# A change to a kernel

A Trainium2 kernel in Tile for eight cores. Each change is traced through the code before it is run; then its result is given, and at the end why.

## The kernel

This version passes the check below.

~~~python
from concourse import bass, mybir
F32 = mybir.dt.float32
F16 = mybir.dt.float16
BF16 = mybir.dt.bfloat16
I32 = mybir.dt.int32
U32 = mybir.dt.uint32
ACT = mybir.ActivationFunctionType
OP = mybir.AluOpType
ENG = mybir.EngineType
C = 288
KT = 3
KR = 96
NH = 16
HD = 18
NE = 4
HID = 1152
HT = 9
SHIFT = 40.0
SM = HD ** -0.5
GRP = ((0, 6), (6, 6), (12, 4))
GOF = {h: (g, h - h0) for g, (h0, n) in enumerate(GRP) for h in range(h0, h0 + n)}
def input_shard_spec():
    return {"x": ("core_a", None, None), "cond_1152": ("core_a", None)}
def kernel(tc, ins, outs):
    nc = tc.nc
    out = outs[0]
    x, cond = ins["x"], ins["cond_1152"]
    w_ad, b_ad = ins["L0_cond_w_adaln"], ins["L0_cond_b_adaln"]
    w_qkv, b_qkv = ins["L0_cond_w_qkv"], ins["L0_cond_b_qkv"]
    w_pr, b_pr = ins["L0_cond_w_proj"], ins["L0_cond_b_proj"]
    w_gt = ins["L0_cond_w_gate"]
    w1, b1 = ins["L0_cond_w1"], ins["L0_cond_b1"]
    w2, b2 = ins["L0_cond_w2"], ins["L0_cond_b2"]
    def row(ap1d):
        return ap1d.rearrange("(o n) -> o n", o=1)
    def kr(t):
        return 97 if t == 0 else 96
    with (
        tc.sbuf_pool(name="cst", bufs=1) as cst,
        tc.sbuf_pool(name="wk", bufs=2) as wk,
        tc.sbuf_pool(name="pp", bufs=6) as pp,
        tc.psum_pool(name="ps", bufs=2) as ps,
        tc.manual_schedule(engines={ENG.PE, ENG.Activation, ENG.DVE, ENG.Pool, ENG.SP}),
    ):
        def work(name="w"):
            return ps.tile([128, 512], F32, name=name, tag="w", bufs=3)
        pid = nc.sync.partition_id()
        xs = cst.tile([128, 4, 2, C], BF16, name="xs")
        xr = x.rearrange("o t c -> (o t) c")
        for j in range(4):
            off = ((pid + j) % 4) * 256
            nc.sync.dma_start(
                out=xs[:, j], in_=xr[bass.ds(off, 256), :].rearrange("(p i) c -> p i c", p=128)
            )
        ccol = cst.tile([96, KT], BF16, name="ccol")
        nc.scalar.dma_start(out=ccol[:], in_=cond.rearrange("o (t k) -> k (o t)", k=96))
        wad = cst.tile([97, KT, 6 * C], BF16, name="wad")
        wadv = w_ad.rearrange("(t k) n -> k t n", k=KR)
        nc.scalar.dma_start(out=wad[0:96, :, 0 : 2 * C], in_=wadv[:, :, 0 : 2 * C])
        wq = cst.tile([97, KT, 3 * C], BF16, name="wq")
        wqv = w_qkv.rearrange("(t k) n -> k t n", k=KR)
        nc.scalar.dma_start(out=wq[0:96, :, 0 : 2 * C], in_=wqv[:, :, 0 : 2 * C])
        nshift = cst.tile([128, 1], F32, name="nshift")
        nc.vector.memset(nshift[:], -SHIFT)
        ident = cst.tile([128, 128], F16, name="ident")
        nc.gpsimd.memset(ident[:], 1.0)
        nc.gpsimd.affine_select(
            out=ident[:], in_=ident[:], compare_op=OP.is_equal, fill=0.0, base=0,
            pattern=[[-1, 128]], channel_multiplier=1,
        )
        mask = cst.tile([108, 6], F32, name="mask")
        nc.gpsimd.memset(mask[:], 1.0)
        nc.gpsimd.affine_select(
            out=mask[:], in_=mask[:], compare_op=OP.is_ge, fill=0.0, base=0,
            pattern=[[-HD, 6]], channel_multiplier=1,
        )
        nc.gpsimd.affine_select(
            out=mask[:], in_=mask[:], compare_op=OP.is_ge, fill=0.0, base=HD - 1,
            pattern=[[HD, 6]], channel_multiplier=-1,
        )
        nc.gpsimd.dma_start(out=wad[96:97, 0, :], in_=row(b_ad))
        nc.gpsimd.dma_start(out=wq[96:97, 0, :], in_=row(b_qkv))
        nc.scalar.dma_start(out=wq[0:96, :, 2 * C : 3 * C], in_=wqv[:, :, 2 * C : 3 * C])
        nc.sync.dma_start(out=wad[0:96, :, 2 * C : 6 * C], in_=wadv[:, :, 2 * C : 6 * C])
        wp = cst.tile([97, KT, C], BF16, name="wp")
        nc.sync.dma_start(out=wp[0:96], in_=w_pr.rearrange("(t k) n -> k t n", k=KR))
        wg = cst.tile([96, KT, NE], BF16, name="wg")
        w1s = [cst.tile([97, KT, HID], BF16, name=f"w1_{e}") for e in range(NE)]
        w2s = [cst.tile([128, HT, C], BF16, name=f"w2_{e}") for e in range(NE)]
        b2s = cst.tile([1, NE, C], BF16, name="b2s")
        nc.sync.dma_start(out=wg[:], in_=w_gt.rearrange("(t k) n -> k t n", k=KR))
        for e in range(NE):
            nc.sync.dma_start(out=w1s[e][0:96], in_=w1[e].rearrange("(t k) n -> k t n", k=KR))
        for e in range(NE):
            nc.sync.dma_start(out=w2s[e][:], in_=w2[e].rearrange("(p j) n -> p j n", p=128))
        ones1 = cst.tile([1, 128], BF16, name="ones1")
        nc.vector.memset(ones1[:], 1.0)
        scol = cst.tile([97, KT, 128], F16, name="scol")
        nc.vector.memset(scol[96:97, 0, :], 1.0)
        hT = [cst.tile([97, KT, 256], F16, name=f"hT{j}") for j in range(4)]
        xnT = [cst.tile([97, KT, 128], F16, name=f"xnT{i}") for i in range(2)]
        aT = [cst.tile([97, KT, 128], F16, name=f"aT{i}") for i in range(2)]
        v_sb = [cst.tile([128, NH, HD + 1], F16, name=f"v{tt}") for tt in range(8)]
        iota4 = cst.tile([128, NE], F32, name="iota4")
        for j in range(4):
            nc.vector.memset(hT[j][96:97, 0, :], 1.0)
        zz = cst.tile([128, NH * (HD + 1)], F16, name="zz")
        nc.vector.memset(zz[:], 0.0)
        def late_consts():
            for tt in range(8):
                nc.gpsimd.memset(v_sb[tt][:, :, HD : HD + 1], 1.0)
            nc.gpsimd.dma_start(out=wp[96:97, 0, :], in_=row(b_pr))
            for i in range(2):
                nc.gpsimd.memset(xnT[i][96:97, 0, :], 1.0)
                nc.gpsimd.memset(aT[i][96:97, 0, :], 1.0)
            for e in range(NE):
                nc.gpsimd.memset(iota4[:, e : e + 1], float(e))
            for e in range(NE):
                nc.gpsimd.dma_start(out=w1s[e][96:97, 0, :], in_=b1[e : e + 1, :])
            nc.gpsimd.dma_start(out=b2s[:], in_=b2.rearrange("(o e) n -> o e n", o=1))
        modc = cst.tile([96, 4, KT], F32, name="modc")
        scc = cst.tile([97, KT], F16, name="scc")
        nc.vector.memset(scc[96:97], 1.0)
        def silu():
            sth = wk.tile([96, KT], F32, name="sth")
            nc.scalar.activation(out=sth[:], in_=ccol[:], func=ACT.Tanh, scale=0.5)
            sth2 = wk.tile([96, KT], F32, name="sth2")
            nc.vector.tensor_scalar(out=sth2[:], in0=sth[:], scalar1=0.5, scalar2=0.5, op0=OP.mult, op1=OP.add)
            nc.vector.tensor_mul(out=scc[0:96], in0=sth2[:], in1=ccol[:])
        def mod_cols(parts, slot, name):
            pm = work(name)
            n = len(parts)
            for a, part in enumerate(parts):
                for ch in range(KT):
                    for t in range(KT):
                        c0 = part * C + ch * 96
                        nc.tensor.matmul(
                            pm[0:96, a * KT + ch : a * KT + ch + 1],
                            lhsT=wad[0 : kr(t), t, c0 : c0 + 96], rhs=scc[0 : kr(t), t : t + 1],
                            start=(t == 0), stop=(t == KT - 1),
                        )
            nc.vector.tensor_copy(out=modc[:, slot : slot + n], in_=pm[0:96, 0 : n * KT].rearrange("p (a t) -> p a t", a=n))
            nc.vector.tensor_scalar_add(out=modc[:, slot + 1], in0=modc[:, slot + 1], scalar1=1.0)
        half = cst.tile([128, 2], F32, name="half")
        nc.vector.memset(half[:], -0.5)
        euler = cst.tile([128, 1], F32, name="euler")
        nc.vector.memset(euler[:], 2.718281828459045)
        def rsqrt(y, v):
            nc.gpsimd.tensor_scalar(out=y, in0=v, scalar1=1e-6, scalar2=None, op0=OP.add)
            nc.gpsimd.tensor_tensor(out=y, in0=y, in1=half[:, 0 : y.shape[1]], op=OP.pow)
        xhs = {}
        def ln_stats(j):
            mv = wk.tile([128, 2, 2], F32, name=f"mv{j}", tag="mv")
            for i in range(2):
                st = wk.tile([128, 6], F32, name=f"st{j}{i}", tag="st")
                nc.vector.bn_stats(out=st[:], in_=xs[:, j, i])
                nc.vector.bn_aggr(out=mv[:, i], in_=st[:])
            y = wk.tile([128, 2], F32, name=f"rs{j}", tag="rs")
            rsqrt(y[:], mv[:, :, 1])
            xh = wk.tile([128, 2, C], F16, name=f"xh{j}", tag="xh")
            for i in range(2):
                eng = nc.vector if j == 0 else nc.gpsimd
                eng.tensor_scalar(out=xh[:, i], in0=xs[:, j, i], scalar1=mv[:, i, 0:1], scalar2=y[:, i : i + 1], op0=OP.subtract, op1=OP.mult)
            xhs[j] = xh
        pts = {}
        def ln_trans(j):
            xh = xhs[j]
            pt = ps.tile([96, KT, 256], F16, name=f"pt{j}", tag="w", bufs=3)
            for t in range(KT):
                for i in range(2):
                    nc.tensor.transpose(pt[:, t, i * 128 : (i + 1) * 128], xh[:, i, t * 96 : (t + 1) * 96], ident[:])
            pts[j] = pt
        def ln_mod(j):
            pt = pts[j]
            for t in range(KT):
                o = hT[j][0:96, t]
                if j == 0 and t != 1:
                    nc.scalar.activation(out=o, in_=pt[:, t], func=ACT.Identity, scale=modc[:, 1, t : t + 1], bias=modc[:, 0, t : t + 1])
                else:
                    nc.vector.tensor_scalar(out=o, in0=pt[:, t], scalar1=modc[:, 1, t : t + 1], scalar2=modc[:, 0, t : t + 1], op0=OP.mult, op1=OP.add)
        kT = [cst.tile([108, 3, 256], F16, name=f"kT{j}") for j in range(4)]
        qs = cst.tile([108, 3, 128], F16, name="qs")
        qbd = [[cst.tile([108, n, 128], F16, name=f"qbd{i}{g}") for g, (h0, n) in enumerate(GRP)] for i in range(2)]
        def qk_mm(base, g, j, dst):
            h0, n = GRP[g]
            c0 = base + h0 * HD
            for t in range(KT):
                nc.tensor.matmul(dst, lhsT=wq[0 : kr(t), t, c0 : c0 + n * HD], rhs=hT[j][0 : kr(t), t], start=(t == 0), stop=(t == KT - 1))
        def q_group(g):
            h0, n = GRP[g]
            m = n * HD
            pq = work(f"pq{g}")
            qk_mm(0, g, 0, pq[0:m, 0:256])
            src = pq[0:m, 0:128].unsqueeze(1)
            nc.vector.tensor_mul(
                out=qbd[0][g][0:m, 0:4], in0=src.broadcast_to([m, 4, 128]),
                in1=mask[0:m, 0:4].unsqueeze(2).broadcast_to([m, 4, 128]),
            )
            for h in range(4, n):
                if g == 0:
                    nc.scalar.activation(out=qbd[0][g][0:m, h], in_=pq[0:m, 0:128], func=ACT.Copy, scale=mask[0:m, h : h + 1])
                else:
                    nc.vector.tensor_scalar(out=qbd[0][g][0:m, h], in0=pq[0:m, 0:128], scalar1=mask[0:m, h : h + 1], scalar2=None, op0=OP.mult)
            nc.vector.tensor_copy(out=qs[0:m, g], in_=pq[0:m, 128:256])
        def q_late(g):
            h0, n = GRP[g]
            m = n * HD
            for h in range(n):
                nc.gpsimd.tensor_scalar(out=qbd[1][g][0:m, h], in0=qs[0:m, g], scalar1=mask[0:m, h : h + 1], scalar2=None, op0=OP.mult)
        def k_groups(gs, j):
            pk = work(f"pk{gs[0]}{j}")
            for a, g in enumerate(gs):
                m = GRP[g][1] * HD
                qk_mm(C, g, j, pk[0:m, a * 256 : a * 256 + 256])
            m = GRP[gs[0]][1] * HD
            nc.vector.tensor_copy(out=kT[j][0:m, gs[0] : gs[0] + len(gs)], in_=pk[0:m, 0 : 256 * len(gs)].rearrange("p (a n) -> p a n", n=256))
        def v_tile(tt):
            j, i = divmod(tt, 2)
            pv = work(f"pv{tt}")
            for t in range(KT):
                nc.tensor.matmul(pv[:, 0:C], lhsT=hT[j][0 : kr(t), t, i * 128 : (i + 1) * 128], rhs=wq[0 : kr(t), t, 2 * C : 3 * C], start=(t == 0), stop=(t == KT - 1))
            nc.vector.tensor_copy(out=v_sb[tt][:, :, 0:HD], in_=pv[:, 0:C].rearrange("p (h d) -> p h d", h=NH))
        gbc = cst.tile([128, 2, C], F32, name="gbc")
        wpg = cst.tile([97, KT, C], F16, name="wpg")
        def mod_rows(a, part):
            pg = work(f"pg{a}")
            for t in range(KT):
                nc.tensor.matmul(pg[:, 0:C], lhsT=scol[0 : kr(t), t], rhs=wad[0 : kr(t), t, part * C : (part + 1) * C], start=(t == 0), stop=(t == KT - 1))
            nc.vector.tensor_copy(out=gbc[:, a], in_=pg[:, 0:C])
        def scale_wp():
            for t in range(KT):
                nc.gpsimd.tensor_mul(out=wpg[0 : kr(t), t], in0=wp[0 : kr(t), t], in1=gbc[0 : kr(t), 0])
        tiles = [(i, h, kt) for i in range(2) for c in range(4) for g in range(3) for kt in (2 * c, 2 * c + 1)
                 for h in range(GRP[g][0], GRP[g][0] + GRP[g][1])]
        NU = len(tiles) // 8
        s_t, p_t = {}, {}
        def scores(u):
            s = ps.tile([128, 2, 4, 128], F32, name=f"s{u}", tag="s", bufs=2)
            tl = tiles[u * 8 : u * 8 + 8]
            for bk in range(2):
                b = tl[bk * 4 : bk * 4 + 4]
                a = 0
                while a < 4:
                    i, h, kt = b[a]
                    g, hl = GOF[h]
                    n = 1
                    while a + n < 4 and b[a + n][2] == kt and GOF[b[a + n][1]][0] == g and b[a + n][1] == h + n:
                        n += 1
                    m = GRP[g][1] * HD
                    nc.tensor.matmul(
                        s[:, bk, a : a + n].rearrange("p a q -> p (a q)"),
                        lhsT=kT[kt // 2][0:m, g, (kt % 2) * 128 : (kt % 2) * 128 + 128],
                        rhs=qbd[i][g][0:m, hl : hl + n].rearrange("p a q -> p (a q)"),
                        start=True, stop=True,
                    )
                    a += n
            s_t[u] = s
        def expu(u):
            p = pp.tile([128, 8, 128], BF16, name=f"p{u}", tag="p")
            nc.scalar.activation(out=p[:], in_=s_t.pop(u)[:].rearrange("p b a q -> p (b a) q"), func=ACT.Exp, scale=SM, bias=nshift[:])
            p_t[u] = p
        po = {}
        def zero_mm(dst, start):
            nc.tensor.matmul(dst[:].rearrange("p h d -> p (h d)"), lhsT=zz[:, 0:128], rhs=zz[:], start=start, stop=not start)
        def pvu(u):
            p = p_t.pop(u)
            for a, (i, h, kt) in enumerate(tiles[u * 8 : u * 8 + 8]):
                first = i not in po
                if first:
                    po[i] = ps.tile([128, NH, HD + 1], F32, name=f"po{i}", tag="o", bufs=1)
                    zero_mm(po[i], True)
                nc.tensor.matmul(po[i][:, h], lhsT=p[:, a], rhs=v_sb[kt][:, h], start=False, stop=False)
            if (h, kt) == (NH - 1, 7):
                zero_mm(po[i], False)
        x1 = cst.tile([128, 2, C], F32, name="x1")
        cw = cst.tile([128, 2, NE], F32, name="cw")
        st8 = {}
        def norm_o(i):
            rl = wk.tile([128, NH], F32, name=f"rl{i}", tag="rl")
            nc.vector.reciprocal(out=rl[:], in_=po[i][:, :, HD])
            at = wk.tile([128, C], F16, name=f"at{i}", tag="at")
            nc.vector.tensor_mul(
                out=at[:].rearrange("p (h d) -> p h d", h=NH), in0=po[i][:, :, 0:HD],
                in1=rl[:].unsqueeze(2).broadcast_to([128, NH, HD]),
            )
            st8["at", i] = at
        def at_T(i):
            pt = ps.tile([96, KT, 128], F16, name=f"pat{i}", tag="w", bufs=3)
            for t in range(KT):
                nc.tensor.transpose(pt[:, t], st8["at", i][:, t * 96 : (t + 1) * 96], ident[:])
            nc.vector.tensor_copy(out=aT[i][0:96], in_=pt[:])
        def proj(i):
            pj = work(f"pj{i}")
            for t in range(KT):
                nc.tensor.matmul(pj[:, 0:C], lhsT=aT[i][0 : kr(t), t], rhs=wpg[0 : kr(t), t], start=(t == 0), stop=(t == KT - 1))
            nc.vector.tensor_add(out=x1[:, i], in0=pj[:, 0:C], in1=xs[:, 0, i])
            st = wk.tile([128, 6], F32, name=f"st2{i}", tag="st")
            nc.vector.bn_stats(out=st[:], in_=x1[:, i])
            mv = wk.tile([128, 2], F32, name=f"mv2{i}", tag="mv2")
            nc.vector.bn_aggr(out=mv[:], in_=st[:])
            y = wk.tile([128, 1], F32, name=f"y2{i}", tag="y2")
            rsqrt(y[:], mv[:, 1:2])
            xh = wk.tile([128, C], F16, name=f"xh2{i}", tag="xh2")
            nc.vector.tensor_scalar(out=xh[:], in0=x1[:, i], scalar1=mv[:, 0:1], scalar2=y[:], op0=OP.subtract, op1=OP.mult)
            st8["xh", i] = xh
        def xn_T(i):
            pt = ps.tile([96, KT, 128], F16, name=f"pt2{i}", tag="w", bufs=3)
            for t in range(KT):
                nc.tensor.transpose(pt[:, t], st8["xh", i][:, t * 96 : (t + 1) * 96], ident[:])
            for t in range(KT):
                nc.vector.tensor_scalar(out=xnT[i][0:96, t], in0=pt[:, t], scalar1=modc[:, 3, t : t + 1], scalar2=modc[:, 2, t : t + 1], op0=OP.mult, op1=OP.add)
        def gate_mm(i):
            pg = work(f"pgt{i}")
            for t in range(KT):
                nc.tensor.matmul(pg[:, 0:NE], lhsT=xnT[i][0:96, t], rhs=wg[:, t], start=(t == 0), stop=(t == KT - 1))
            lg = wk.tile([128, 8], F32, name=f"lg{i}", tag="lg")
            nc.vector.memset(lg[:], -3.0e38)
            nc.vector.tensor_copy(out=lg[:, 0:NE], in_=pg[:, 0:NE])
            m8 = wk.tile([128, 8], F32, name=f"m8{i}", tag="m8")
            nc.vector.max(out=m8[:], in_=lg[:])
            ix = wk.tile([128, 8], U32, name=f"ix{i}", tag="ix")
            nc.vector.max_index(out=ix[:], in_max=m8[:], in_values=lg[:])
            d = wk.tile([128, 1], F32, name=f"d{i}", tag="d")
            nc.vector.tensor_sub(out=d[:], in0=m8[:, 1:2], in1=m8[:, 0:1])
            ex = wk.tile([128, 1], F32, name=f"ex{i}", tag="ex")
            nc.gpsimd.tensor_tensor(out=ex[:], in0=euler[:], in1=d[:], op=OP.pow)
            ixf = wk.tile([128, 2], F32, name=f"ixf{i}", tag="ixf")
            nc.vector.tensor_copy(out=ixf[:], in_=ix[:, 0:2])
            st8["g", i] = (ixf, ex)
        def gate_fin(i):
            ixf, ex = st8["g", i]
            w = wk.tile([128, 2], F32, name=f"gw{i}", tag="gw")
            nc.vector.tensor_scalar(out=w[:, 0:1], in0=ex[:], scalar1=1.0, scalar2=None, op0=OP.add)
            nc.vector.reciprocal(out=w[:, 0:1], in_=w[:, 0:1])
            nc.vector.tensor_mul(out=w[:, 1:2], in0=w[:, 0:1], in1=ex[:])
            m0 = wk.tile([128, NE], F32, name=f"gm{i}", tag="gm")
            nc.vector.tensor_scalar(out=m0[:], in0=iota4[:], scalar1=ixf[:, 0:1], scalar2=w[:, 0:1], op0=OP.is_equal, op1=OP.mult)
            nc.vector.tensor_scalar(out=cw[:, i], in0=iota4[:], scalar1=ixf[:, 1:2], scalar2=w[:, 1:2], op0=OP.is_equal, op1=OP.mult)
            nc.vector.tensor_add(out=cw[:, i], in0=cw[:, i], in1=m0[:])
        pre = [cst.tile([128, 4, 128], F16, name=f"pre{b}") for b in range(9)]
        hm = [[cst.tile([128, HT, 128], F16, name=f"hm{i}{e}") for e in range(NE)] for i in range(2)]
        def w1_block(i, f0, n):
            pw = work(f"pw{i}_{f0}")
            for u in range(n):
                e, ht = divmod(f0 + u, HT)
                for t in range(KT):
                    nc.tensor.matmul(
                        pw[:, u * 128 : (u + 1) * 128],
                        lhsT=w1s[e][0 : kr(t), t, ht : HID : HT], rhs=xnT[i][0 : kr(t), t],
                        start=(t == 0), stop=(t == KT - 1),
                    )
            return pw[:, 0 : n * 128].rearrange("p (u q) -> p u q", u=n)
        acc = cst.tile([128, 2, C], F32, name="acc")
        t1 = cst.tile([128, 2, C], F32, name="t1")
        ob = cst.tile([128, 2, C], BF16, name="ob")
        def gelu(dst_i, f0, n, src):
            a = 0
            while a < n:
                e, ht = divmod(f0 + a, HT)
                m = min(n - a, HT - ht)
                nc.scalar.activation(out=hm[dst_i][e][:, ht : ht + m], in_=src[:, a : a + m], func=ACT.Gelu_apprx_tanh)
                a += m
        def w2_expert(i, e):
            pw = work(f"pw2{i}{e}")
            nc.tensor.matmul(pw[:, 0:C], lhsT=ones1[:], rhs=b2s[:, e], start=True, stop=False)
            for ht in range(HT):
                nc.tensor.matmul(pw[:, 0:C], lhsT=hm[i][e][:, ht], rhs=w2s[e][:, ht], start=False, stop=(ht == HT - 1))
            nc.vector.scalar_tensor_tensor(out=t1[:, i], in0=pw[:, 0:C], scalar=cw[:, i, e : e + 1], in1=gbc[:, 1], op0=OP.mult, op1=OP.mult)
            if e < NE - 1:
                nc.vector.tensor_add(out=acc[:, i], in0=t1[:, i], in1=(x1 if e == 0 else acc)[:, i])
            else:
                nc.vector.tensor_add(out=ob[:, i], in0=t1[:, i], in1=acc[:, i])
        silu()
        mod_cols([0, 1], 0, "pm1")
        ln_stats(0)
        ln_trans(0)
        ln_mod(0)
        q_group(0)
        k_groups((0, 1), 0)
        late_consts()
        scores(0)
        ln_stats(1)
        q_group(1)
        ln_trans(1)
        ln_mod(1)
        nc.vector.tensor_copy(out=scol[0:96], in_=scc[0:96].unsqueeze(2).broadcast_to([96, KT, 128]))
        def w1A(b):
            src = w1_block(0, 4 * b, 4)
            nc.vector.tensor_copy(out=pre[b][:], in_=src)
        hooks = {u: [] for u in range(NU)}
        hooks[0] = [lambda: q_group(2), lambda: k_groups((2,), 0)]
        hooks[1] = [lambda: v_tile(0), lambda: v_tile(1)]
        for c in (1, 2, 3):
            b = 4 * (c - 1)
            if c > 1:
                hooks[b].insert(0, lambda c=c: ln_trans(c))
                hooks[b].insert(1, lambda c=c: ln_mod(c))
            hooks[b + 1].append(lambda c=c: k_groups((0, 1), c))
            if c < 3:
                hooks[b + 1].append(lambda c=c: ln_stats(c + 1))
            hooks[b + 2].append(lambda c=c: k_groups((2,), c))
            hooks[b + 2].append(lambda c=c: v_tile(2 * c))
            hooks[b + 3].append(lambda c=c: v_tile(2 * c + 1))
        hooks[12] += [lambda: mod_cols([3, 4], 2, "pm2"), lambda: q_late(0)]
        hooks[13] += [lambda: mod_rows(0, 2), lambda: q_late(1), lambda: q_late(2), scale_wp]
        hooks[14] += [lambda: mod_rows(1, 5)]
        hooks[15] += [lambda: norm_o(0)]
        hooks[17] += [lambda: at_T(0)]
        hooks[18] += [lambda: proj(0)]
        hooks[21] += [lambda: xn_T(0)]
        hooks[22] += [lambda: gate_mm(0)]
        hooks[24] += [lambda: gate_fin(0)]
        for b in range(9):
            hooks[23 + b].append(lambda b=b: w1A(b))
        npv = 0
        for u in range(NU):
            if u == 0:
                scores(1)
            expu(u)
            if u + 2 < NU:
                scores(u + 2)
            while npv <= (u - 2 if u < 10 else u):
                pvu(npv)
                npv += 1
            for f in hooks[u]:
                f()
        norm_o(1)
        for b in range(9):
            gelu(0, 4 * b, 4, pre[b][:])
            if b == 1:
                at_T(1)
            if b == 2:
                proj(1)
            if b == 3:
                w2_expert(0, 0)
            if b == 5:
                w2_expert(0, 1)
            if b == 6:
                xn_T(1)
                gate_mm(1)
        w2_expert(0, 2)
        w2_expert(0, 3)
        for b in range(9):
            gelu(1, 4 * b, 4, w1_block(1, 4 * b, 4))
            if b == 4:
                w2_expert(1, 0)
            if b == 6:
                w2_expert(1, 1)
            if b == 3:
                gate_fin(1)
        w2_expert(1, 2)
        w2_expert(1, 3)
        every = cst.tile([128, 8, 2, C], BF16, name="every")
        with tc.collective(replica_groups=[list(range(8))], shared_outs=[every[:]], sems=1) as cc:
            (recv,) = cc.sems
            inc = cc.remote_dma_broadcast_einops(
                every[:].rearrange("p r i c -> p r (i c)"), ob[:].rearrange("p i c -> p (i c)"),
                remote_sem=recv, repeat="R p f -> S p R f",
            )
            cc.wait_inc(recv, inc, acquire=[every[:]])
        nc.sync.dma_start(
            out=out.rearrange("b t c -> (b t) c").rearrange("(r p i) c -> p r i c", r=8, p=128), in_=every[:]
        )
~~~

## The check

Each version is built for the chip and then run in the instruction-level simulator with its race detector on. The run must end, and the outputs must be finite and agree with the reference within bounds. A version can fail by a data race, a semaphore race, a deadlock, NaN or inf, wrong values, a read of memory that it has not written, or a refusal by the build. The simulator fills memory that was never written with NaN and refuses most reads of bytes that still belong to an earlier tile. Tile gives a tile its slot at its first write; tiles of one tag take their slots in the order in which the code first writes them, while other ready work may be reordered; a deadlock over slots is found when the kernel is built. The race detector takes semaphore waits and drains, with what follows from them, as order. Queue order serves between TensorE's matmuls and transposes, except in the row-tile case below; on another engine it does not order a compute instruction's write after an earlier compute instruction's read, whatever the distance. It also counts as data races, when nothing orders them, two engines on one PSUM bank and 32-partition quadrant, reads included; two matmuls from different row tiles of one tiling mode into one bank and quadrant; and two Pool instructions in which different Q7 cores both read or both write the same 16 partitions, the cores being counted from each operand's start partition. A wait on an engine's compute instruction covers its earlier compute instructions. Most reads of SBUF or PSUM bytes last written under another tensor's name are refused, padding included.

## Change 1, to the kernel above

~~~diff
--- before.py
+++ after.py
@@ -20,7 +20,7 @@
 GRP = ((0, 6), (6, 6), (12, 4))
 GOF = {h: (g, h - h0) for g, (h0, n) in enumerate(GRP) for h in range(h0, h0 + n)}
 def input_shard_spec():
-    return {"x": ("core_a", None, None), "cond_1152": ("core_a", None)}
+    return {"x": ("core_a", ("core_b", "hbm"), None), "cond_1152": ("core_a", None)}
 def kernel(tc, ins, outs):
     nc = tc.nc
     out = outs[0]
@@ -43,23 +43,29 @@
         tc.manual_schedule(engines={ENG.PE, ENG.Activation, ENG.DVE, ENG.Pool, ENG.SP}),
     ):
         def work(name="w"):
-            return ps.tile([128, 512], F32, name=name, tag="w", bufs=3)
-        pid = nc.sync.partition_id()
-        xs = cst.tile([128, 4, 2, C], BF16, name="xs")
-        xr = x.rearrange("o t c -> (o t) c")
-        for j in range(4):
-            off = ((pid + j) % 4) * 256
-            nc.sync.dma_start(
-                out=xs[:, j], in_=xr[bass.ds(off, 256), :].rearrange("(p i) c -> p i c", p=128)
-            )
+            return ps.tile([128, 512], F32, name=name, tag="w", bufs=2)
+        xs = cst.tile([128, 2, C], BF16, name="xs")
+        nc.sync.dma_start(out=xs[:], in_=x.rearrange("o (p i) c -> p (o i) c", p=128))
         ccol = cst.tile([96, KT], BF16, name="ccol")
         nc.scalar.dma_start(out=ccol[:], in_=cond.rearrange("o (t k) -> k (o t)", k=96))
         wad = cst.tile([97, KT, 6 * C], BF16, name="wad")
         wadv = w_ad.rearrange("(t k) n -> k t n", k=KR)
         nc.scalar.dma_start(out=wad[0:96, :, 0 : 2 * C], in_=wadv[:, :, 0 : 2 * C])
+        nc.scalar.dma_start(out=wad[96:97, 0, :], in_=row(b_ad))
         wq = cst.tile([97, KT, 3 * C], BF16, name="wq")
-        wqv = w_qkv.rearrange("(t k) n -> k t n", k=KR)
-        nc.scalar.dma_start(out=wq[0:96, :, 0 : 2 * C], in_=wqv[:, :, 0 : 2 * C])
+        nc.sync.dma_start(out=wq[0:96], in_=w_qkv.rearrange("(t k) n -> k t n", k=KR))
+        nc.sync.dma_start(out=wq[96:97, 0, :], in_=row(b_qkv))
+        nc.sync.dma_start(out=wad[0:96, :, 2 * C : 6 * C], in_=wadv[:, :, 2 * C : 6 * C])
+        wp = cst.tile([97, KT, C], BF16, name="wp")
+        nc.sync.dma_start(out=wp[0:96], in_=w_pr.rearrange("(t k) n -> k t n", k=KR))
+        nc.sync.dma_start(out=wp[96:97, 0, :], in_=row(b_pr))
+        wg = cst.tile([96, KT, NE], BF16, name="wg")
+        nc.sync.dma_start(out=wg[:], in_=w_gt.rearrange("(t k) n -> k t n", k=KR))
+        b2s = cst.tile([1, NE, C], BF16, name="b2s")
+        nc.sync.dma_start(out=b2s[:], in_=b2.rearrange("(o e) n -> o e n", o=1))
+        w1s = [cst.tile([97, KT, HID], BF16, name=f"w1_{e}") for e in range(NE)]
+        w2s = [cst.tile([128, HT, C], BF16, name=f"w2_{e}") for e in range(NE)]
+        pid = nc.vector.partition_id()
         nshift = cst.tile([128, 1], F32, name="nshift")
         nc.vector.memset(nshift[:], -SHIFT)
         ident = cst.tile([128, 128], F16, name="ident")
@@ -78,46 +84,39 @@
             out=mask[:], in_=mask[:], compare_op=OP.is_ge, fill=0.0, base=HD - 1,
             pattern=[[HD, 6]], channel_multiplier=-1,
         )
-        nc.gpsimd.dma_start(out=wad[96:97, 0, :], in_=row(b_ad))
-        nc.gpsimd.dma_start(out=wq[96:97, 0, :], in_=row(b_qkv))
-        nc.scalar.dma_start(out=wq[0:96, :, 2 * C : 3 * C], in_=wqv[:, :, 2 * C : 3 * C])
-        nc.sync.dma_start(out=wad[0:96, :, 2 * C : 6 * C], in_=wadv[:, :, 2 * C : 6 * C])
-        wp = cst.tile([97, KT, C], BF16, name="wp")
-        nc.sync.dma_start(out=wp[0:96], in_=w_pr.rearrange("(t k) n -> k t n", k=KR))
-        wg = cst.tile([96, KT, NE], BF16, name="wg")
-        w1s = [cst.tile([97, KT, HID], BF16, name=f"w1_{e}") for e in range(NE)]
-        w2s = [cst.tile([128, HT, C], BF16, name=f"w2_{e}") for e in range(NE)]
-        b2s = cst.tile([1, NE, C], BF16, name="b2s")
-        nc.sync.dma_start(out=wg[:], in_=w_gt.rearrange("(t k) n -> k t n", k=KR))
-        for e in range(NE):
-            nc.sync.dma_start(out=w1s[e][0:96], in_=w1[e].rearrange("(t k) n -> k t n", k=KR))
-        for e in range(NE):
-            nc.sync.dma_start(out=w2s[e][:], in_=w2[e].rearrange("(p j) n -> p j n", p=128))
         ones1 = cst.tile([1, 128], BF16, name="ones1")
         nc.vector.memset(ones1[:], 1.0)
         scol = cst.tile([97, KT, 128], F16, name="scol")
         nc.vector.memset(scol[96:97, 0, :], 1.0)
-        hT = [cst.tile([97, KT, 256], F16, name=f"hT{j}") for j in range(4)]
+        hT = cst.tile([97, KT, 256], F16, name="hT")
+        nc.vector.memset(hT[96:97, 0, :], 1.0)
         xnT = [cst.tile([97, KT, 128], F16, name=f"xnT{i}") for i in range(2)]
         aT = [cst.tile([97, KT, 128], F16, name=f"aT{i}") for i in range(2)]
-        v_sb = [cst.tile([128, NH, HD + 1], F16, name=f"v{tt}") for tt in range(8)]
+        v_sb = [cst.tile([128, 2, NH, HD + 1], F16, name=f"v{j}") for j in range(4)]
+        kT = [cst.tile([108, 3, 256], F16, name=f"kT{j}") for j in range(4)]
+        vsend = cst.tile([128, 2, C], F16, name="vsend")
+        allk = cst.tile([108, 8, 768], F16, name="allk")
+        allv = cst.tile([128, 8, 2 * C], F16, name="allv")
         iota4 = cst.tile([128, NE], F32, name="iota4")
-        for j in range(4):
-            nc.vector.memset(hT[j][96:97, 0, :], 1.0)
         zz = cst.tile([128, NH * (HD + 1)], F16, name="zz")
         nc.vector.memset(zz[:], 0.0)
+        nc.vector.memset(kT[0][64:108, 2], 0.0)
         def late_consts():
-            for tt in range(8):
-                nc.gpsimd.memset(v_sb[tt][:, :, HD : HD + 1], 1.0)
-            nc.gpsimd.dma_start(out=wp[96:97, 0, :], in_=row(b_pr))
+            for j in range(4):
+                nc.gpsimd.memset(v_sb[j][:, :, :, HD : HD + 1], 1.0)
             for i in range(2):
                 nc.gpsimd.memset(xnT[i][96:97, 0, :], 1.0)
                 nc.gpsimd.memset(aT[i][96:97, 0, :], 1.0)
             for e in range(NE):
                 nc.gpsimd.memset(iota4[:, e : e + 1], float(e))
+        def late_weights():
+            sink = cst.tile([1, 16], F16, name="sink")
+            nc.sync.dma_start(out=sink[:], in_=allv[0:1, 0, 0:16])
             for e in range(NE):
-                nc.gpsimd.dma_start(out=w1s[e][96:97, 0, :], in_=b1[e : e + 1, :])
-            nc.gpsimd.dma_start(out=b2s[:], in_=b2.rearrange("(o e) n -> o e n", o=1))
+                nc.sync.dma_start(out=w1s[e][0:96], in_=w1[e].rearrange("(t k) n -> k t n", k=KR))
+                nc.sync.dma_start(out=w1s[e][96:97, 0, :], in_=b1[e : e + 1, :])
+            for e in range(NE):
+                nc.sync.dma_start(out=w2s[e][:], in_=w2[e].rearrange("(p j) n -> p j n", p=128))
         modc = cst.tile([96, 4, KT], F32, name="modc")
         scc = cst.tile([97, KT], F16, name="scc")
         nc.vector.memset(scc[96:97], 1.0)
@@ -148,49 +147,40 @@
         def rsqrt(y, v):
             nc.gpsimd.tensor_scalar(out=y, in0=v, scalar1=1e-6, scalar2=None, op0=OP.add)
             nc.gpsimd.tensor_tensor(out=y, in0=y, in1=half[:, 0 : y.shape[1]], op=OP.pow)
-        xhs = {}
-        def ln_stats(j):
-            mv = wk.tile([128, 2, 2], F32, name=f"mv{j}", tag="mv")
+        def ln1():
+            mv = wk.tile([128, 2, 2], F32, name="mv")
             for i in range(2):
-                st = wk.tile([128, 6], F32, name=f"st{j}{i}", tag="st")
-                nc.vector.bn_stats(out=st[:], in_=xs[:, j, i])
+                st = wk.tile([128, 6], F32, name=f"st{i}", tag="st")
+                nc.vector.bn_stats(out=st[:], in_=xs[:, i])
                 nc.vector.bn_aggr(out=mv[:, i], in_=st[:])
-            y = wk.tile([128, 2], F32, name=f"rs{j}", tag="rs")
+            y = wk.tile([128, 2], F32, name="rs")
             rsqrt(y[:], mv[:, :, 1])
-            xh = wk.tile([128, 2, C], F16, name=f"xh{j}", tag="xh")
+            xh = wk.tile([128, 2, C], F16, name="xh")
             for i in range(2):
-                eng = nc.vector if j == 0 else nc.gpsimd
-                eng.tensor_scalar(out=xh[:, i], in0=xs[:, j, i], scalar1=mv[:, i, 0:1], scalar2=y[:, i : i + 1], op0=OP.subtract, op1=OP.mult)
-            xhs[j] = xh
-        pts = {}
-        def ln_trans(j):
-            xh = xhs[j]
-            pt = ps.tile([96, KT, 256], F16, name=f"pt{j}", tag="w", bufs=3)
-            for t in range(KT):
-                for i in range(2):
+                nc.vector.tensor_scalar(out=xh[:, i], in0=xs[:, i], scalar1=mv[:, i, 0:1], scalar2=y[:, i : i + 1], op0=OP.subtract, op1=OP.mult)
+            pt = ps.tile([96, KT, 256], F16, name="pt", tag="w", bufs=2)
+            for i in range(2):
+                for t in range(KT):
                     nc.tensor.transpose(pt[:, t, i * 128 : (i + 1) * 128], xh[:, i, t * 96 : (t + 1) * 96], ident[:])
-            pts[j] = pt
-        def ln_mod(j):
-            pt = pts[j]
-            for t in range(KT):
-                o = hT[j][0:96, t]
-                if j == 0 and t != 1:
+            mod_cols([0, 1], 0, "pm1")
+            for t in range(KT):
+                o = hT[0:96, t]
+                if t != 1:
                     nc.scalar.activation(out=o, in_=pt[:, t], func=ACT.Identity, scale=modc[:, 1, t : t + 1], bias=modc[:, 0, t : t + 1])
                 else:
                     nc.vector.tensor_scalar(out=o, in0=pt[:, t], scalar1=modc[:, 1, t : t + 1], scalar2=modc[:, 0, t : t + 1], op0=OP.mult, op1=OP.add)
-        kT = [cst.tile([108, 3, 256], F16, name=f"kT{j}") for j in range(4)]
         qs = cst.tile([108, 3, 128], F16, name="qs")
         qbd = [[cst.tile([108, n, 128], F16, name=f"qbd{i}{g}") for g, (h0, n) in enumerate(GRP)] for i in range(2)]
-        def qk_mm(base, g, j, dst):
+        def qk_mm(base, g, dst):
             h0, n = GRP[g]
             c0 = base + h0 * HD
             for t in range(KT):
-                nc.tensor.matmul(dst, lhsT=wq[0 : kr(t), t, c0 : c0 + n * HD], rhs=hT[j][0 : kr(t), t], start=(t == 0), stop=(t == KT - 1))
+                nc.tensor.matmul(dst, lhsT=wq[0 : kr(t), t, c0 : c0 + n * HD], rhs=hT[0 : kr(t), t], start=(t == 0), stop=(t == KT - 1))
         def q_group(g):
             h0, n = GRP[g]
             m = n * HD
             pq = work(f"pq{g}")
-            qk_mm(0, g, 0, pq[0:m, 0:256])
+            qk_mm(0, g, pq[0:m, 0:256])
             src = pq[0:m, 0:128].unsqueeze(1)
             nc.vector.tensor_mul(
                 out=qbd[0][g][0:m, 0:4], in0=src.broadcast_to([m, 4, 128]),
@@ -207,19 +197,25 @@
             m = n * HD
             for h in range(n):
                 nc.gpsimd.tensor_scalar(out=qbd[1][g][0:m, h], in0=qs[0:m, g], scalar1=mask[0:m, h : h + 1], scalar2=None, op0=OP.mult)
-        def k_groups(gs, j):
-            pk = work(f"pk{gs[0]}{j}")
+        def k_groups(gs):
+            pk = work(f"pk{gs[0]}")
             for a, g in enumerate(gs):
                 m = GRP[g][1] * HD
-                qk_mm(C, g, j, pk[0:m, a * 256 : a * 256 + 256])
+                qk_mm(C, g, pk[0:m, a * 256 : a * 256 + 256])
             m = GRP[gs[0]][1] * HD
-            nc.vector.tensor_copy(out=kT[j][0:m, gs[0] : gs[0] + len(gs)], in_=pk[0:m, 0 : 256 * len(gs)].rearrange("p (a n) -> p a n", n=256))
-        def v_tile(tt):
-            j, i = divmod(tt, 2)
-            pv = work(f"pv{tt}")
-            for t in range(KT):
-                nc.tensor.matmul(pv[:, 0:C], lhsT=hT[j][0 : kr(t), t, i * 128 : (i + 1) * 128], rhs=wq[0 : kr(t), t, 2 * C : 3 * C], start=(t == 0), stop=(t == KT - 1))
-            nc.vector.tensor_copy(out=v_sb[tt][:, :, 0:HD], in_=pv[:, 0:C].rearrange("p (h d) -> p h d", h=NH))
+            nc.vector.tensor_copy(out=kT[0][0:m, gs[0] : gs[0] + len(gs)], in_=pk[0:m, 0 : 256 * len(gs)].rearrange("p (a n) -> p a n", n=256))
+        def v_tile(i):
+            pv = work(f"pv{i}")
+            for t in range(KT):
+                nc.tensor.matmul(pv[:, 0:C], lhsT=hT[0 : kr(t), t, i * 128 : (i + 1) * 128], rhs=wq[0 : kr(t), t, 2 * C : 3 * C], start=(t == 0), stop=(t == KT - 1))
+            nc.vector.tensor_copy(out=vsend[:, i], in_=pv[:, 0:C])
+            nc.vector.tensor_copy(out=v_sb[0][:, i, :, 0:HD], in_=vsend[:, i].rearrange("p (h d) -> p h d", h=NH))
+        def slot(j):
+            return (pid // 4) * 4 + (pid + j) % 4
+        def recv_k(j):
+            nc.vector.tensor_copy(out=kT[j][:].rearrange("p g n -> p (g n)").unsqueeze(1), in_=allk[:, bass.ds(slot(j), 1)])
+        def recv_v(j):
+            nc.vector.tensor_copy(out=v_sb[j][:, :, :, 0:HD], in_=allv[:, bass.ds(slot(j), 1)].rearrange("p o (i h d) -> p (o i) h d", i=2, h=NH))
         gbc = cst.tile([128, 2, C], F32, name="gbc")
         wpg = cst.tile([97, KT, C], F16, name="wpg")
         def mod_rows(a, part):
@@ -230,7 +226,7 @@
         def scale_wp():
             for t in range(KT):
                 nc.gpsimd.tensor_mul(out=wpg[0 : kr(t), t], in0=wp[0 : kr(t), t], in1=gbc[0 : kr(t), 0])
-        tiles = [(i, h, kt) for i in range(2) for c in range(4) for g in range(3) for kt in (2 * c, 2 * c + 1)
+        tiles = [(i, h, kt) for i, cs in ((0, (0,)), (1, (0,)), (0, (1, 2, 3)), (1, (1, 2, 3))) for c in cs for g in range(3) for kt in (2 * c, 2 * c + 1)
                  for h in range(GRP[g][0], GRP[g][0] + GRP[g][1])]
         NU = len(tiles) // 8
         s_t, p_t = {}, {}
@@ -264,13 +260,14 @@
             nc.tensor.matmul(dst[:].rearrange("p h d -> p (h d)"), lhsT=zz[:, 0:128], rhs=zz[:], start=start, stop=not start)
         def pvu(u):
             p = p_t.pop(u)
+            last = u in (19, 31)
             for a, (i, h, kt) in enumerate(tiles[u * 8 : u * 8 + 8]):
                 first = i not in po
                 if first:
-                    po[i] = ps.tile([128, NH, HD + 1], F32, name=f"po{i}", tag="o", bufs=1)
+                    po[i] = ps.tile([128, NH, HD + 1], F32, name=f"po{i}", tag="o", bufs=2)
                     zero_mm(po[i], True)
-                nc.tensor.matmul(po[i][:, h], lhsT=p[:, a], rhs=v_sb[kt][:, h], start=False, stop=False)
-            if (h, kt) == (NH - 1, 7):
+                nc.tensor.matmul(po[i][:, h], lhsT=p[:, a], rhs=v_sb[kt // 2][:, kt % 2, h], start=False, stop=False)
+            if last:
                 zero_mm(po[i], False)
         x1 = cst.tile([128, 2, C], F32, name="x1")
         cw = cst.tile([128, 2, NE], F32, name="cw")
@@ -285,7 +282,7 @@
             )
             st8["at", i] = at
         def at_T(i):
-            pt = ps.tile([96, KT, 128], F16, name=f"pat{i}", tag="w", bufs=3)
+            pt = ps.tile([96, KT, 128], F16, name=f"pat{i}", tag="w", bufs=2)
             for t in range(KT):
                 nc.tensor.transpose(pt[:, t], st8["at", i][:, t * 96 : (t + 1) * 96], ident[:])
             nc.vector.tensor_copy(out=aT[i][0:96], in_=pt[:])
@@ -293,7 +290,7 @@
             pj = work(f"pj{i}")
             for t in range(KT):
                 nc.tensor.matmul(pj[:, 0:C], lhsT=aT[i][0 : kr(t), t], rhs=wpg[0 : kr(t), t], start=(t == 0), stop=(t == KT - 1))
-            nc.vector.tensor_add(out=x1[:, i], in0=pj[:, 0:C], in1=xs[:, 0, i])
+            nc.vector.tensor_add(out=x1[:, i], in0=pj[:, 0:C], in1=xs[:, i])
             st = wk.tile([128, 6], F32, name=f"st2{i}", tag="st")
             nc.vector.bn_stats(out=st[:], in_=x1[:, i])
             mv = wk.tile([128, 2], F32, name=f"mv2{i}", tag="mv2")
@@ -304,7 +301,7 @@
             nc.vector.tensor_scalar(out=xh[:], in0=x1[:, i], scalar1=mv[:, 0:1], scalar2=y[:], op0=OP.subtract, op1=OP.mult)
             st8["xh", i] = xh
         def xn_T(i):
-            pt = ps.tile([96, KT, 128], F16, name=f"pt2{i}", tag="w", bufs=3)
+            pt = ps.tile([96, KT, 128], F16, name=f"pt2{i}", tag="w", bufs=2)
             for t in range(KT):
                 nc.tensor.transpose(pt[:, t], st8["xh", i][:, t * 96 : (t + 1) * 96], ident[:])
             for t in range(KT):
@@ -371,55 +368,50 @@
             else:
                 nc.vector.tensor_add(out=ob[:, i], in0=t1[:, i], in1=acc[:, i])
         silu()
-        mod_cols([0, 1], 0, "pm1")
-        ln_stats(0)
-        ln_trans(0)
-        ln_mod(0)
+        ln1()
         q_group(0)
-        k_groups((0, 1), 0)
+        k_groups((0, 1))
         late_consts()
         scores(0)
-        ln_stats(1)
-        q_group(1)
-        ln_trans(1)
-        ln_mod(1)
+        k_groups((2,))
         nc.vector.tensor_copy(out=scol[0:96], in_=scc[0:96].unsqueeze(2).broadcast_to([96, KT, 128]))
+        def exchange():
+            with tc.collective(replica_groups=[list(range(8))], shared_outs=[allk[:], allv[:]], sems=2) as cc:
+                for sem, dst, src in zip(cc.sems, (allk[:], allv[:]), (kT[0][:].rearrange("p g n -> p (g n)"), vsend[:].rearrange("p i c -> p (i c)"))):
+                    inc = cc.remote_dma_broadcast_einops(dst, src, remote_sem=sem, repeat="R p f -> S p R f")
+                    cc.wait_inc(sem, inc, acquire=[dst])
+            late_weights()
         def w1A(b):
             src = w1_block(0, 4 * b, 4)
             nc.vector.tensor_copy(out=pre[b][:], in_=src)
         hooks = {u: [] for u in range(NU)}
-        hooks[0] = [lambda: q_group(2), lambda: k_groups((2,), 0)]
-        hooks[1] = [lambda: v_tile(0), lambda: v_tile(1)]
-        for c in (1, 2, 3):
-            b = 4 * (c - 1)
-            if c > 1:
-                hooks[b].insert(0, lambda c=c: ln_trans(c))
-                hooks[b].insert(1, lambda c=c: ln_mod(c))
-            hooks[b + 1].append(lambda c=c: k_groups((0, 1), c))
-            if c < 3:
-                hooks[b + 1].append(lambda c=c: ln_stats(c + 1))
-            hooks[b + 2].append(lambda c=c: k_groups((2,), c))
-            hooks[b + 2].append(lambda c=c: v_tile(2 * c))
-            hooks[b + 3].append(lambda c=c: v_tile(2 * c + 1))
-        hooks[12] += [lambda: mod_cols([3, 4], 2, "pm2"), lambda: q_late(0)]
-        hooks[13] += [lambda: mod_rows(0, 2), lambda: q_late(1), lambda: q_late(2), scale_wp]
-        hooks[14] += [lambda: mod_rows(1, 5)]
-        hooks[15] += [lambda: norm_o(0)]
-        hooks[17] += [lambda: at_T(0)]
-        hooks[18] += [lambda: proj(0)]
-        hooks[21] += [lambda: xn_T(0)]
-        hooks[22] += [lambda: gate_mm(0)]
-        hooks[24] += [lambda: gate_fin(0)]
-        for b in range(9):
-            hooks[23 + b].append(lambda b=b: w1A(b))
+        pre_hooks = {u: [] for u in range(NU)}
+        pre_hooks[0] = [lambda: q_group(1)]
+        hooks[0] = [lambda: q_group(2), lambda: v_tile(0), lambda: v_tile(1), exchange]
+        hooks[1] = [lambda: q_late(0), lambda: q_late(1), lambda: q_late(2)]
+        hooks[3] += [lambda: mod_cols([3, 4], 2, "pm2")]
+        hooks[4] += [lambda: mod_rows(0, 2), scale_wp]
+        hooks[5] += [lambda: mod_rows(1, 5), lambda: recv_k(1)]
+        hooks[6] += [lambda: recv_k(2), lambda: recv_k(3)]
+        hooks[7] += [lambda: recv_v(1)]
+        hooks[8] += [lambda: recv_v(2), lambda: recv_v(3)]
+        hooks[19] += [lambda: norm_o(0)]
+        hooks[21] += [lambda: at_T(0)]
+        hooks[22] += [lambda: proj(0)]
+        hooks[25] += [lambda: xn_T(0)]
+        hooks[26] += [lambda: gate_mm(0), lambda: gate_fin(0)]
+        for b in range(6):
+            hooks[26 + b].append(lambda b=b: w1A(b))
         npv = 0
         for u in range(NU):
+            for f in pre_hooks[u]:
+                f()
             if u == 0:
                 scores(1)
             expu(u)
             if u + 2 < NU:
                 scores(u + 2)
-            while npv <= (u - 2 if u < 10 else u):
+            while npv <= (u - 2 if u < 11 else u):
                 pvu(npv)
                 npv += 1
             for f in hooks[u]:
@@ -427,17 +419,18 @@
         norm_o(1)
         for b in range(9):
             gelu(0, 4 * b, 4, pre[b][:])
-            if b == 1:
+            if b == 0:
+                w1A(6)
                 at_T(1)
-            if b == 2:
+                w1A(7)
                 proj(1)
-            if b == 3:
+                w1A(8)
+            if b == 5:
                 w2_expert(0, 0)
-            if b == 5:
                 w2_expert(0, 1)
-            if b == 6:
                 xn_T(1)
                 gate_mm(1)
+                gate_fin(1)
         w2_expert(0, 2)
         w2_expert(0, 3)
         for b in range(9):
@@ -446,8 +439,6 @@
                 w2_expert(1, 0)
             if b == 6:
                 w2_expert(1, 1)
-            if b == 3:
-                gate_fin(1)
         w2_expert(1, 2)
         w2_expert(1, 3)
         every = cst.tile([128, 8, 2, C], BF16, name="every")
~~~

### Trace

1. Hunks in order.
- `input_shard_spec`: x is split eight ways. `xs` becomes [128,2,C], filled by one DMA. `pid` moves to DVE. Tag w drops to 2 slots.
- Bias rows, `wp`, `wg` and `b2s` move to the sync or scalar queue.
- `hT` is single and `v_sb` is [128,2,NH,19] × 4. New tiles: `vsend`, `allk`, `allv`. `kT[0][64:108, 2]` is zeroed. `late_weights` adds `sink`.
- `ln1` merges the layer-norm steps. `k_groups` and `v_tile` serve only the own chunk. `slot`, `recv_k`, `recv_v` are new.
- `tiles` is reordered, tag o gets 2 slots, and closing is `u in (19, 31)`.
- `exchange` is a new two-semaphore collective. Hooks and tail order are rewritten.

2. Are the x rows right? Previously chunk j=0 was `off = (pid % 4)*256` of 1024 rows, token p*2+i. Now x is [1,256,C], read as `"o (p i) c -> p (o i) c"`, again token p*2+i. The output uses `(r p i)` with r=8, so core r must own rows r*256 onward. That holds if (core_b, hbm) counts as pid%4. The mesh order is not printed, but the spec's order core_a, core_b, hbm matches.

3. Bias DMAs leave gpsimd for HWDGE queues, where the Trainium skill forbids casts. Are any source dtypes different? `wad`, `wq`, `ccol` were already BF16 targets of scalar or sync DMAs, so those inputs are BF16. The dtypes of `b_ad`, `b_qkv`, `b1` and the other biases are not printed. One drawing function serves all the inputs, which makes a common dtype likely; this remains a residue.

4. PSUM: s is 2 × 4096 B = 4 banks. o is 16·19·4 = 1216 B, one bank, × 2. w is 2048 B × 2. The total is 4+2+2 = 8 banks, exactly full.

5. Can two w slots lock? In `ln1`, `pt` is written first and `pm1` second. The `modc` copy frees `pm1`, then ACT and DVE read `pt`. `pq0` takes `pt`'s slot after those readers, none of which needs `pq0`. Elsewhere each work tile is filled and evacuated before a third is written. In the second loop `w1_block(1,·)` is drained by `gelu` and `w2_expert` by DVE, with inputs already issued. No cycle arises.

6. SBUF: removed are 3456 (`xs`) and 4608 (`hT`); added are 12288 (`allk`), 9216 (`allv`), 1152 (`vsend`), and a small `sink`. The large tiles plus `pp` come to about 179 KB and `wk` to a few more, against about 212,800 usable bytes. Space holds with a wide margin.

7. Tile order: (i=0,c=0) is 32 tiles, u0–3; (1,0) is u4–7; (0,1..3) is u8–19; (1,1..3) is u20–31. Both closing units end their own i, so `zero_mm(po[i], False)` lands rightly. `po0` and `po1` are open together from `pvu(4)`. Does one `start=True` clear the other? A clear covers only its own bank, and each tile has a whole bank.

8. Operands of scores, with u+2 issued before `hooks[u]`:
- u0 uses g0; `q_group(0)` and `k_groups((0, 1))` precede it.
- u1 reaches g1 heads 6–9; `pre_hooks[0]` runs `q_group(1)` first.
- u2 (tiles 16–23) is g1 throughout.
- u3 is g2, issued at u=1, after `q_group(2)` in hooks[0] and `k_groups((2,))` earlier.
- u4 needs `qbd[1]`, issued at u=2; `q_late` is in hooks[1].
- u8 needs `kT[1]`, issued at u=6; `recv_k(1)` is in hooks[5].
- u12 needs `kT[2]`, issued at u=10; u16 needs `kT[3]`; both copies are in hooks[6].

9. Values: `pvu(0)` runs at u=2, after `v_tile` in hooks[0]. `pvu(8)` runs at u=10, after `recv_v(1)` in hooks[7]. At u=11, 9, 10 and 11 run. `pvu(12)` follows hooks[8]. At most three p tiles are alive in code order, out of six. The ones column comes from `late_consts`; `recv_v` writes only 0:HD.

10. Is anything sent unwritten? `kT[0]` groups 0 and 1 fill 108 rows. Group 2 gets 0:72 from the copy, and rows 64:108 were set by `nc.vector.memset(kT[0][64:108, 2], 0.0)`. The overlap 64:72 is ordered memset then copy under Tile. All 768 columns on 108 partitions are defined. `vsend` has both i halves written in hooks[0] before `exchange`.

11. Received slots: for pid=5, j=3, (5//4)*4+(8%4) = 4; for j=1, 4+2 = 6. Range is 0–7 and the other chunks of one batch are hit exactly. Key order may rotate, but K and V use the same j. Shapes: `recv_k` is [108,1,768] on both sides; `recv_v` turns 576 into 2·16·18. Offsets are element-aligned, and all operands start at partition 0.

12. Semaphores and remote writes: each transfer has its own `sem`, and `acquire=[dst]` precedes any reader. `sink` reads `allv` only after that. Nothing rewrites `kT[0]` or `vsend`, so the outgoing DMA reads have no later writer. Could peers hang? Each core's K send needs its local work of u≤0, and its V send only its peers' K sends, which read nothing received. If the waits sit on Pool, `q_late` is delayed, not blocked. The final `every` collective has separate memory. The builder's rule for a 108-partition broadcast is not printed and the Trainium skill does not say.

13. Two engines on one bank: in `ln1`, ACT reads t=0,2 of `pt` and DVE t=1. The language's bank-level tracking serialises such a pair within one tensor. `q_group(0)` likewise.

14. Weights: `late_weights` is issued in hooks[0]; first use is `w1A(0)` in hooks[26]. Row 96 of each `w1s` is written by its b1 DMA. `scale_wp` in hooks[4] follows `mod_rows(0, 2)` and reads `wp` row 96, loaded on sync. `mod_cols([3, 4], 2, ...)` in hooks[3] precedes `xn_T(0)` in hooks[25].

15. Tail: `w1A(0..5)` in hooks 26–31, 6–8 at b=0; `gelu(0, 24..)` reads `pre[6]` at b=6, later. `proj(1)` at b=0 precedes `xn_T(1)` at b=5. `gate_fin(1)` precedes `w2_expert(1, 0)`. `w2_expert(0, 0)` and `(0, 1)` at b=5 need hm tiles 0–17; 24 are done by then. `w2_expert(0, 2)` follows the loop.

16. Weighing: no traced access lacks a writer or an order. The residues are bias dtypes on HWDGE, the shard axis order and the 108-row broadcast. The riskiest new access is `recv_k` reading `allk`, including rows 72–107 of group 2; it is closed by `cc.wait_inc(sem, inc, acquire=[dst])` together with the memset of `kT[0][64:108, 2]`. The forecast is a pass.

Verdict before the run: it passes the check (chance of passing: 76 in 100).

### Result

The version passed the check.

## Why change 1 passed

A near version read memory that it had not written, or went out of bounds:

~~~text
concourse.bass_interp.WorkerFailure: Worker process crashed during simulation: 1 (exit code 1), 2 (exit code 1), 3 (exit code 1), 4 (exit code 1), 5 (exit code 1), 6 (exit code 1), 7 (exit code 1), 8 (exit code 1)
Worker 1 raised RuntimeError: Attempt to read data for sbuf tensor hm02_199 (id: 70) accessed memory that's uninitialized
(The other workers' errors are in this exception's `raised`, and on stderr.)
~~~

From that version to this one:

~~~diff
--- before.py
+++ after.py
@@ -430,7 +430,7 @@
                 w2_expert(0, 1)
                 xn_T(1)
-                w2_expert(0, 2)
                 gate_mm(1)
                 gate_fin(1)
+        w2_expert(0, 2)
         w2_expert(0, 3)
         for b in range(9):
~~~

The easiest place to break is the moved tail. `w2_expert(i, e)` reads all nine tiles of `hm[i][e]`: `lhsT=hm[i][e][:, ht]` for `ht` 0–8. `gelu(0, 4 * b, 4, pre[b][:])` writes flat tiles 4b to 4b+3, where tile f belongs to expert f//9.

At `b == 5` the gelu stands before the `if`, so tiles 0–23 are written. Experts 0 and 1 need tiles 0–17, complete since b=4, so the two calls are safe. Expert 2 needs 18–26; tiles 24–26 come only from `gelu(0, 24, 4, …)` at b=6.

The near version put `w2_expert(0, 2)` inside `if b == 5:`. Its message, "hm02_199 … accessed memory that's uninitialized", names `hm[0][2]`; only `w2_expert(0, 2)` reads it, and `ht` 6–8 is the only part not yet written. This version calls `w2_expert(0, 2)` after the loop, when all 36 tiles exist.

The rule is a read before any write in program order. It comes from the check and the message: Tile tracks an access against earlier writes in the code, so a read does not wait for a write issued later.

The trace in hindsight. The forecast was right. Step 15 decided it: "24 are done by then" against tiles 0–17 recounts correctly, and it places `w2_expert(0, 2)` after the loop, though without counting expert 2's need of 18–26.

Step 12 is false in "its V send only its peers' K sends": without `block_collective=True`, `cc.wait_inc` does not hold the V send here; the V send does not wait for any peer's K. The no-hang conclusion stands, since neither the K send nor the V send waits for those counts. Step 1 is also wrong, harmlessly, that `wp` and `wg` move queue: `wp[0:96]` and `wg` were on sync before, and only the `wp` bias row moved.

Step 5's "`pq0` takes `pt`'s slot" is a guess; the slot comes from the free pool. Steps 2, 3 and 12 rested on the unprinted mesh order, bias dtypes and 108-partition broadcast rule; the pass settles these in the simulator, not on the chip (not run).

To carry over. When consumer calls are moved earlier into a loop whose blocks straddle expert boundaries (4 tiles per trip, 9 per expert), count the last tile each call reads against those already written at that trip.
